# A change to a kernel

A Trainium2 kernel in raw Bass. Each change is traced through the code before it is run; then its result is given, and at the end why.

## The inputs

From the reference program:

~~~python
kernel_name = 'mk_adaln_ffn_d2_seqx_r4_0bfec2'
~~~

The reference program's inputs, by name, type and shape:

~~~text
x: float32 [64, 64, 1024]
cond_128: float32 [64, 128]
fside_S_0: float32 [64]
L0_cond_weight: float32 [64, 16, 9]
L0_cond_c_weight: float32 [64, 128]
L0_ffn_base_w: float32 [1024, 1024]
L0_ffn_base_b: float32 [1024]
L0_ffn_A: float32 [64, 1024]
L0_ffn_B: float32 [16, 1024, 64]
L0_ffn_router_w: float32 [16, 1024]
L1_cond_W0: float32 [128, 128]
L1_cond_b0: float32 [128]
L1_cond_W1: float32 [128, 128]
L1_cond_b1: float32 [128]
L1_cond_W2: float32 [128, 8]
L1_cond_b2: float32 [8]
L1_cond_weight: float32 [8, 64, 64, 1]
L1_cond_bias_k: float32 [8, 64]
L1_ffn_base_W: float32 [1024, 1024]
L1_ffn_gate_W: float32 [28, 1024]
L1_ffn_lora_A: float32 [28, 8, 1024]
L1_ffn_lora_B: float32 [28, 1024, 8]
~~~

## The kernel

This version passes the check below. Parts that the changes do not touch are left out, as marked.

~~~python
from contextlib import ExitStack
import concourse.bass as bass
from concourse import mybir
F32 = mybir.dt.float32
F32R = mybir.dt.float32r
U32 = mybir.dt.uint32
ALU = mybir.AluOpType
ACT = mybir.ActivationFunctionType
AX = mybir.AxisListType
P = 128
NS, C, L = 64, 64, 1024
TILES = NS * C // P
HALF = 512
GROUPS, CI, TAPS, PAD = 4, 16, 9, 4
BLK = 8
NB = L // BLK
NG = 2 * GROUPS
KC = L // P
E0, R0 = 16, 64
AR = R0 + E0
E1, R1 = 28, 8
ER1 = E1 * R1
K1 = ER1 // 2
GC = E1 + ER1
MIX = 8
EPS = 1e-6
SCALE0, SCALE1 = 32.0 / 64.0, 16.0 / 8.0
LO = BLK - 1
SLOTS = 3 * BLK - 1
ROUTE = 10
B0, B1 = 3 * P, HALF
def base_columns(b, width):
    return slice(min(b * width, L), min((b + 1) * width, L))
# ... lines 34 to 36 left out
PREP_A = 3 * KC
PREP = PREP_A + 2 * KC
def build(nc, x, cond, side, conv_w, ctx_w, w0, bias0, loraA0, loraB0, router, cW0, cb0, cW1, cb1,
          cW2, cb2, mix_w, mix_b, w1, gate, loraA1, loraB1, out):
    ctx = ExitStack()
    with ctx:
        def sem(name):
            return ctx.enter_context(nc.semaphore(name))
        def sb(stack, name, shape, dt=F32):
            return stack.enter_context(nc.sbuf_tensor(name, shape, dt))
        bank = [ctx.enter_context(nc.psum_tensor(n, [P, HALF], F32))
                for n in ("z0", "z1", "z2", "c0", "c1", "t0", "t1", "prep")]
        z = bank[0:3]
        cp = bank[3:5]
        tp = bank[5:7]
        prepp = bank[7]
        def scratch(name, shape):
            return nc.dram_tensor(name, shape, F32, kind="Internal").ap()
        x1_dram = scratch("x1_dram", [TILES * P, L])
        att_dram = scratch("att_dram", [2, TILES, MIX])
# ... lines 57 to 59 left out
        ident = sb(ctx, "ident", [P, P])
# ... lines 61 to 64 left out
        xb = [sb(ctx, f"xb{u}", [P, L]) for u in range(2)]
        att = sb(ctx, "att", [NS, MIX])
        cbT = sb(ctx, "cbT", [P, TILES, GROUPS, 2])
        mbT = sb(ctx, "mbT", [P, TILES, 1])
        mixT = sb(ctx, "mixT", [P, MIX, C])
        attb = sb(ctx, "attb", [P, TILES, MIX])
        lg = sb(ctx, "lg", [P, 32])
        top8 = sb(ctx, "top8", [P, 8])
# ... lines 73 to 90 left out
        pro = ExitStack()
        w0nat = sb(pro, "w0nat", [P, KC, L])
        arnat = sb(pro, "arnat", [AR, L])
        traw = sb(pro, "traw", [P, 2, BLK, C])
# ... lines 95 to 106 left out
        cbias = [sb(pro, f"cbias{j}", [P, 1]) for j in range(2)]
        w2 = sb(pro, "w2", [P, MIX])
        b2b = sb(pro, "b2b", [NS, MIX])
        mixbias = sb(pro, "mixbias", [MIX, 2, C])
        hid = [sb(pro, f"hid{j}", [P, NS]) for j in range(2)]
        attT = sb(pro, "attT", [MIX, NS])
        astat = sb(pro, "astat", [NS, 4])
        pro.close()
        bh = sb(s0, "bh", [P, KC, L], F32R)
        bl = sb(s0, "bl", [P, KC, L], F32R)
        s0b = ExitStack()
        th = sb(s0b, "th", [P, 2, GROUPS, BLK, CI], F32R)
# ... lines 119 to 125 left out
        x8l = sb(s0b, "x8l", [P, NG, NB + 1], F32R)
        mid = sb(s0b, "mid", [P, L])
        bnat_stack = ExitStack()
        bnat = [sb(bnat_stack, f"bnat{j}", [P, 2, BLK, R0]) for j in range(2)]
        bnat_stack.close()
        hTh = sb(s0b, "hTh", [P, KC, P], F32R)
        hTl = sb(s0b, "hTl", [P, KC, P], F32R)
        w1nat = sb(s0b, "w1nat", [64, HALF])
        lbnat = sb(s0b, "lbnat", [64, E1, R1])
        gnat = sb(s0b, "gnat", [E1, 64])
        lanat = sb(s0b, "lanat", [K1, 2, 64])
        stage = [sb(s0b, f"stage_{s}", [P, 508], F32R) for s in ("hi", "lo")]
# ... lines 138 to 160 left out
        id_zero, id_ready, iota_ready = sem("id_zero"), sem("id_ready"), sem("iota_ready")
        pads_ready, taps_zero, ones_ready = sem("pads_ready"), sem("taps_zero"), sem("ones_ready")
        w0_in = [sem(f"w0_in{j}") for j in range(KC)]
        b_in = [sem(f"b_in{j}") for j in range(2)]
        b_ready = [sem(f"b_ready{j}") for j in range(2)]
        ar_in, c_in, ctxw_in, side_in = sem("ar_in"), sem("c_in"), sem("ctxw_in"), sem("side_in")
        mlp_in, mixw_in, conv_in, bias0_in = sem("mlp_in"), sem("mixw_in"), sem("conv_in"), sem("bias0_in")
        condT_ps, condT_sb, rep_ready, ctx_ps, cbT_ready = (sem(n) for n in ("condT_ps", "condT_sb", "rep_ready", "ctx_ps", "cbT_ready"))
        hid_ps, hid_ready = sem("hid_ps"), sem("hid_ready")
        att_ps, att_max, att_exp, att_ready, att_stored = (sem(n) for n in ("att_ps", "att_max", "att_exp", "att_ready", "att_stored"))
        attT_ps, attT_sb, mb_ps, mbT_ready = (sem(n) for n in ("attT_ps", "attT_sb", "mb_ps", "mbT_ready"))
        attb_in = sem("attb_in")
        taps_ps, taps_sb, traw_in, th_ready, tl_ready = (sem(n) for n in ("taps_ps", "taps_sb", "traw_in", "th_ready", "tl_ready"))
        mixT_ps, mixT_ready = sem("mixT_ps"), sem("mixT_ready")
        prep_ps, prep_hi, prep_lo = sem("prep_ps"), sem("prep_hi"), sem("prep_lo")
        x_in = [sem(f"x_in{u}") for u in range(2)]
        xd_ready, x8_in, x8_hi, x8_lo = (sem(n) for n in ("xd_ready", "x8_in", "x8_hi", "x8_lo"))
        xb_ready = sem("xb_ready")
        w1_in, w1_ps, w1_hi, w1_lo, w1_stored = (sem(n) for n in ("w1_in", "w1_ps", "w1_hi", "w1_lo", "w1_stored"))
# ... lines 180 to 198 left out
        a0, a1 = layer("l0", 3), layer("l1", 2)
# ... lines 200 to 204 left out
        mprod_done, msum_done, mix_hi, mix_lo, mix_zero = (sem(n) for n in ("mprod_done", "msum_done", "mix_hi", "mix_lo", "mix_zero"))
# ... lines 206 to 217 left out
        lb_st = [d.rearrange("k p (i o) -> i p k o", o=64) for d in lb_dram]
        def row(ap, n):
            return ap.rearrange("(a n) -> a n", a=1).to_broadcast([n, ap.shape[0]])
        def pbank(q):
            return (tp[0], tp[1], cp[0], cp[1])[q % 4]
        def prep_places(w, b):
            for q in range(PREP_A):
                n, k = divmod(q, KC)
                yield w[n][:, k, :], pbank(q)[:, 0:W0B[n]]
            for q in range(PREP_A, PREP):
                k, hj = divmod(q - PREP_A, 2)
                yield (b[:, k, :].rearrange("q (p j) -> q j p", j=BLK)[:, 4 * hj:4 * hj + 4, :],
                       pbank(q)[:, :].rearrange("q (j p) -> q j p", p=P))
        def b_turn(k):
            return xb[k % 2][:, :].rearrange("p (j e r) -> p j e r", j=BLK, e=2)
        def y_places(s, y, b):
            if s is a0:
                return (y[:, :, C * b:C * (b + 1)].rearrange("p j (g c) -> p g j c", c=CI),
                        tp[b][:, :].rearrange("p (g j c) -> p g j c", g=GROUPS, c=CI))
            return y[:, 4 * b:4 * b + 4, :], tp[b][:, :].rearrange("p (k r) -> p k r", r=P)
        block = ctx.enter_context(nc.Block())
        @block.sync
        def _(sp):
            def load_x(i, u):
                sp.dma_start(xin[u][:, :], x_t[2 * i + u]).then_inc(x_in[u], 16)
            def spread_x(t, first=False):
                sp.wait_ge(xd_ready, t + 1)
                if not first:
                    sp.wait_ge(a0.c_ps[1], t)
                for n in range(NG):
                    sp.dma_start(x8[:, n, :], xd[CI * n:CI * (n + 1), :, :]).then_inc(x8_in, 16)
            def load_w1(i, u):
                sp.dma_start(w1nat[:, :], w1_t[u, i]).then_inc(w1_in, 16)
                if u == 0:
                    with nc.allow_non_contiguous_dma(reason="rank-8 rows"):
                        sp.dma_start(lbnat[:, :, :], lb_t[i]).then_inc(w1_in, 32)
                else:
                    sp.dma_start(gnat[:, :], gate_t[i]).then_inc(w1_in, 16)
                    sp.dma_start(lanat[:, :, :], la_t[i]).then_inc(w1_in, 16)
            def store_w1(i, u, t):
                for s, done in ((0, w1_hi), (1, w1_lo)):
                    sp.wait_ge(done, t + 1)
                    src = stage[s][:, :].bitcast(F32)
                    sp.dma_start(w1_st[s][u, i], src[:, 0:256].rearrange("p (k o) -> p k o", o=64))\
                      .then_inc(w1_stored, 16)
                    if u == 0:
                        sp.dma_start(lb_st[s][i], src[0:K1, 256:384].rearrange("p (k o) -> p k o", o=64))\
                          .then_inc(w1_stored, 16)
                    else:
                        sp.dma_start(g_st[s][i], src[0:64, 256:256 + GC]).then_inc(w1_stored, 16)
            def store_x1(i, u):
                for b in range(3):
                    sp.wait_ge(a0.z_out[b], 2 * i + u + 1)
                sp.dma_start(x1_t[2 * i + u], xb[u][:, :]).then_inc(x1_stored[u], 16)
# ... lines 272 to 284 left out
            sp.dma_start(w2[:, :], cW2).then_inc(mlp_in, 16)
            sp.dma_start(b2b[:, :], row(cb2, NS)).then_inc(mlp_in, 16)
            for s in range(2):
                sp.dma_start(mixbias[:, s, :], mix_b).then_inc(mlp_in, 16)
            mixw_v = mix_w.rearrange("k o i a -> (k o) (i a)").rearrange("(j p) i -> p j i", p=P)
            for s in range(2):
                sp.dma_start(mixnat[:, :, s, :], mixw_v).then_inc(mixw_in, 16)
            for j in range(KC):
                if j >= 2:
                    sp.wait_ge(b_ready[j % 2], j // 2)
                sp.dma_start(bnat[j % 2][:, :, :, :],
                             loraB0[2 * j:2 * j + 2].rearrange("e (p j) r -> p e j r", j=BLK)).then_inc(b_in[j % 2], 16)
                if j == 1:
                    sp.dma_start(bias0b[:, :], row(bias0, P)).then_inc(bias0_in, 16)
                    load_x(0, 1)
                    load_w1(0, 0)
            sp.wait_ge(att_ready, 1)
            sp.dma_start(att_dram.rearrange("s t k -> t s k"), att[:, :]).then_inc(att_stored, 16)
            sp.wait_ge(att_stored, 16)
            for s in range(2):
                sp.dma_start(attb[64 * s:64 * (s + 1), :, :].rearrange("p t k -> p (t k)"),
                             row(att_dram[s].rearrange("t k -> (t k)"), 64)).then_inc(attb_in, 16)
            def step0(i, u, first=False, prefetch=True):
                t = 2 * i + u
                if first:
                    spread_x(1)
                if prefetch:
                    sp.wait_ge(xd_ready, t + 1)
                    sp.wait_ge(xb_ready, t + 1)
                    load_x(i + 1, u)
                if not first:
                    spread_x(t + 1)
                sp.wait_ge(w1_ps, t + 1)
                load_w1(i + u, 1 - u)
                store_w1(i, u, t)
                store_x1(i, u)
            step0(0, 0, first=True)
            step0(0, 1)
            with sp.Fori(1, TILES // 2 - 1) as i:
                step0(i, 0)
                step0(i, 1)
            step0(TILES // 2 - 1, 0, prefetch=False)
            n = TILES // 2 - 1
            def load_x1(i, u):
                sp.dma_start(xin[u][:, :], x1_t[2 * i + u]).then_inc(x1_in[u], 16)
# ... lines 330 to 337 left out
            def load_back(b, s):
                src = g_dram[s] if b == 2 else w1_dram[s][:, base_columns(b, B1)]
                sp.dma_start((w1h, w1l)[s][b][:, :, :].bitcast(F32), src.rearrange("(k p) c -> p k c", p=P))\
                  .then_inc(w1_back[b], 16)
# ... lines 342 to 356 left out
            def step1(i, u, prefetch=True):
                t = 2 * i + u
                for b in range(2):
                    sp.wait_ge(a1.z_out[b], t + 1)
                if prefetch:
                    load_x1(i + 1, u)
                sp.dma_start(out_t[t], xb[u][:, :]).then_inc(out_stored[u], 16)
# ... lines 364 to 372 left out
        def _(pool):
# ... lines 374 to 376 left out
            nc.gpsimd.affine_select(out=ident[:, :], in_=ident[:, :], compare_op=ALU.not_equal, fill=1.0,
                                    base=0, pattern=[[-1, P]], channel_multiplier=1).then_inc(id_ready, 1)
            nc.gpsimd.memset(taps[:, :, :], 0.0).then_inc(taps_zero, 1)
            nc.gpsimd.iota(iota[:, :], pattern=[[1, 32]], base=0, channel_multiplier=0,
                           allow_small_or_imprecise_dtypes=True).then_inc(iota_ready, 1)
            nc.gpsimd.memset(xd[:, 0:PAD, 0:1], 0.0).then_inc(pads_ready, 1)
            nc.gpsimd.memset(xd[:, PAD:BLK, NB:NB + 1], 0.0).then_inc(pads_ready, 1)
            for w in range(2):
                pool.wait_ge(th_ready, w + 1)
                nc.gpsimd.tensor_tensor(tl[:, w, :, :, :], traw[:, w, :, :].rearrange("p j (g c) -> p g j c", c=CI),
                                        th[:, w, :, :, :], ALU.subtract).then_inc(tl_ready, 1)
            for k in range(0, KC, 2):
                pool.wait_ge(b_in[0], 16 * (k // 2 + 1))
                if k >= 2:
                    pool.wait_ge(prep_ps, PREP_A + 2 * (k - 1))
                nc.gpsimd.tensor_copy(b_turn(k).rearrange("p j e r -> p e j r"), bnat[0][:, :, :, :])\
                  .then_inc(b_ready[0], 1)
            pool.wait_ge(bias0_in, 16)
            pool.wait_ge(prep_ps, PREP)
            def residual(i, u, first=False):
                pool.wait_ge(x_in[u], 16 * (i + 1))
                if not first:
                    pool.wait_ge(x1_stored[u], 16 * i)
                nc.gpsimd.tensor_tensor(xb[u][:, :], xin[u][:, :], bias0b[:, :], ALU.add).then_inc(xb_ready, 1)
            residual(0, 0, first=True)
            residual(0, 1, first=True)
# ... lines 403 to 406 left out
        def _(act):
            def copy(o, i_):
                return nc.scalar.activation(o, i_, ACT.Copy)
# ... lines 410 to 415 left out
            def blocks(i, u):
                act.wait_ge(x_in[u], 16 * i + 16)
                v = xin[u][:, :].rearrange("p (m j) -> p j m", j=BLK)
                copy(xd[:, PAD:BLK, 0:NB], v[:, 0:PAD, :])
                copy(xd[:, 0:PAD, 1:NB + 1], v[:, PAD:BLK, :]).then_inc(xd_ready, 1)
            def x8_high(t):
                act.wait_ge(x8_in, 128 * t + 128)
                copy(x8h[:, :, :], x8[:, :, :]).then_inc(x8_hi, 1)
            def y_high(s, t, b):
                act.wait_ge(s.y_ps[b], t + 1)
                copy(*y_places(s, yh, b)).then_inc(s.y_hi[b], 1)
            def exps(s, t):
                act.wait_ge(s.route, ROUTE * t + 3)
                if s is a0:
                    nc.scalar.activation(ex[:, 0:E0], lg[:, 0:E0], ACT.Exp, bias=negm[:, :],
                                         accum_out=exsum[:, :]).then_inc(s.exp, 1)
                else:
                    copy(ex[:, 0:1], negm[:, :]).then_inc(s.exp, 1)
                nc.scalar.activation(e12[:, :], top8[:, 0:2], ACT.Exp, bias=negm[:, :],
                                     accum_out=e12sum[:, :]).then_inc(s.exp, 1)
            high = list(prep_places(w0h, bh))
            def prep_high(first, end):
                for q in range(first, end):
                    act.wait_ge(prep_ps, q + 1)
                    copy(*high[q]).then_inc(prep_hi, 1)
            def hidden(j):
                act.wait_ge(hid_ps, j + 1)
                nc.scalar.activation(hid[j][:, :], z[0][:, NS * j:NS * (j + 1)], ACT.Gelu,
                                     bias=cbias[j][:, :]).then_inc(hid_ready, 1)
            act.wait_ge(taps_zero, 1)
            act.wait_ge(taps_ps, 1)
            copy(taps[:, LO:LO + 8, :], z[0][0:CI, :].rearrange("p (k o) -> p k o", o=C)).then_inc(taps_sb, 1)
            copy(taps[:, LO + 8, :], z[1][0:CI, 0:C]).then_inc(taps_sb, 1)
            act.wait_ge(pads_ready, 2)
            blocks(0, 0)
            prep_high(0, 2)
            act.wait_ge(traw_in, 16 * 2)
            for w in range(2):
                copy(th[:, w, :, :, :], traw[:, w, :, :].rearrange("p j (g c) -> p g j c", c=CI)).then_inc(th_ready, 1)
            prep_high(2, 8)
            act.wait_ge(condT_ps, 2)
            copy(condT[:, :], prepp[:, 0:NS]).then_inc(condT_sb, 1)
            copy(ctxrep[:, :, :, :], prepp[:, NS:NS + C].rearrange("p (g c) -> p g c", c=CI).unsqueeze(2)
                 .to_broadcast([P, GROUPS, BLK, CI])).then_inc(rep_ready, 1)
            act.wait_ge(side_in, 16)
            copy(siderep[:, :, :, :], siderow[:, :].rearrange("p (g c) -> p g c", c=CI).unsqueeze(2)
                 .to_broadcast([1, GROUPS, BLK, CI])).then_inc(rep_ready, 1)
            prep_high(8, 12)
            x8_high(0)
            prep_high(12, 16)
            act.wait_ge(mlp_in, 16 * 8)
            hidden(0)
            prep_high(16, 18)
            hidden(1)
            act.wait_ge(mixT_ps, 1)
            copy(mixT[:, :, :], z[1][:, :].rearrange("p (k o) -> p k o", o=C)).then_inc(mixT_ready, 1)
            prep_high(18, PREP_A)
            act.wait_ge(att_max, 3)
            nc.scalar.activation(att[:, :], lg[0:NS, 0:MIX], ACT.Exp, bias=astat[:, 1:2],
                                 accum_out=astat[:, 2:3]).then_inc(att_exp, 1)
            def regroup(k):
                act.wait_ge(b_in[1], 16 * (k // 2 + 1))
                if k >= 2:
                    act.wait_ge(prep_ps, PREP_A + 2 * (k - 1))
                copy(b_turn(k).rearrange("p j e r -> p e j r"), bnat[1][:, :, :, :]).then_inc(b_ready[1], 1)
            regroup(1)
            y_high(a0, 0, 0)
            y_high(a0, 0, 1)
            def x1_high(i, u):
                act.wait_ge(x1_in[u], 16 * i + 16)
                copy(x1h[:, :], xin[u][:, :]).then_inc(x1_hi, 1)
            def mix_high(t):
                act.wait_ge(msum_done, t + 1)
                for s in range(2):
                    q = slice(64 * s, 64 * (s + 1))
                    copy(mixh[q, q], msum[q, :]).then_inc(mix_hi, 1)
            def mixed_out(t):
                for b in range(2):
                    act.wait_ge(a1.c_ps[b], t + 1)
                    act.wait_ge(mbrow_ready, t + 1)
                    nc.scalar.activation(mid1[:, HALF * b:HALF * (b + 1)], cp[b][:, :], ACT.Identity,
                                         bias=mbrow[:, :]).then_inc(a1.c_out[b], 1)
            def step0(i, u, first=False, last=False):
                t = 2 * i + u
                if not last:
                    act.wait_ge(x8_in, 128 * t + 128)
                    blocks(i + u, 1 - u)
                else:
                    act.wait_ge(a0.c_ps[1], TILES)
                    act.wait_ge(mix_zero, 2)
                    mix_high(0)
                    x1_high(0, 0)
                if first:
                    for k in range(KC):
                        prep_high(PREP_A + 2 * k, PREP_A + 2 * k + 2)
                        if k % 2 and k + 2 < KC:
                            regroup(k + 2)
                exps(a0, t)
                if not last:
                    act.wait_ge(a0.c_ps[1], t + 1)
                    x8_high(t + 1)
                if not first:
                    act.wait_ge(w1_stored, 64 * t)
                act.wait_ge(w1_ps, t + 1)
                copy(stage[0][:, 0:256], prepp[:, 0:256])
                if u == 0:
                    copy(stage[0][0:K1, 256:384], prepp[0:K1, 256:384]).then_inc(w1_hi, 1)
                else:
                    copy(stage[0][0:64, 256:256 + GC], prepp[0:64, 256:256 + GC]).then_inc(w1_hi, 1)
                for b in range(2):
                    act.wait_ge(a0.hT_ps, 2 * t + b + 1)
                    copy(hTh[:, 4 * b:4 * b + 4, :], tp[b][:, :].rearrange("p (k r) -> p k r", r=P))\
                        .then_inc(a0.hT_hi, 1)
                if not last:
                    y_high(a0, t + 1, 0)
                    y_high(a0, t + 1, 1)
                else:
                    mixed_out(0)
                    y_high(a1, 0, 0)
                    y_high(a1, 0, 1)
# ... lines 536 to 562 left out
        def _(dve):
            V = nc.vector
            def x8_low(t):
                dve.wait_ge(x8_hi, t + 1)
                V.tensor_tensor(x8l[:, :, :], x8[:, :, :], x8h[:, :, :], ALU.subtract).then_inc(x8_lo, 1)
            def conv_out(t):
                for b in range(2):
                    dve.wait_ge(a0.c_ps[b], t + 1)
                    v = [a[:, :].rearrange("p (g s m) -> p g s m", g=2, s=2)
                         for a in (mid[:, HALF * b:HALF * (b + 1)], cp[b])]
                    V.tensor_tensor(v[0], v[1], cbT[:, t, 2 * b:2 * b + 2, :].unsqueeze(3)
                                    .to_broadcast([P, 2, 2, NB]), ALU.add).then_inc(a0.c_out[b], 1)
            def y_low(s, t):
                for b in range(2):
                    dve.wait_ge(s.y_hi[b], t + 1)
                    o, v = y_places(s, yl, b)
                    V.tensor_tensor(o, v, y_places(s, yh, b)[0], ALU.subtract).then_inc(s.y_lo[b], 1)
            def routing(s, t, projected, first, experts, scale):
                r = s.route
                def after(k):
                    dve.wait_ge(r, ROUTE * t + k)
# ... lines 584 to 606 left out
            def spread0(t):
                routing(a0, t, base_done[2], SM0 + R0, E0, SCALE0)
                V.tensor_tensor(comb[:, 0:E0], comb1[:, 0:E0], comb2[:, 0:E0], ALU.add).then_inc(a0.hx, 1)
                dve.wait_ge(a0.hx, 2 * t + 1)
                V.tensor_tensor(mid[:, :].rearrange("p (e r) -> p e r", r=R0),
                                z[2][:, SM0:SM0 + R0].unsqueeze(1).to_broadcast([P, E0, R0]),
                                comb[:, 0:E0].unsqueeze(2).to_broadcast([P, E0, R0]), ALU.mult).then_inc(a0.hx, 1)
            def spread1(t):
                routing(a1, t, small_done, SM1, E1, SCALE1)
                V.tensor_tensor(comb[:, 0:E1], comb1[:, 0:E1], comb2[:, 0:E1], ALU.add).then_inc(a1.hx, 1)
                dve.wait_ge(a1.hx, 2 * t + 1)
                V.tensor_tensor(hx1[:, :].rearrange("p (e r) -> p e r", r=R1),
                                z[2][:, SM1 + E1:SM1 + GC].rearrange("p (e r) -> p e r", r=R1),
                                comb[:, 0:E1].unsqueeze(2).to_broadcast([P, E1, R1]), ALU.mult).then_inc(a1.hx, 1)
            high, low = list(prep_places(w0h, bh)), list(prep_places(w0l, bl))
            def prep_low(first, end):
                for q in range(first, end):
                    dve.wait_ge(prep_hi, q + 1)
                    V.tensor_tensor(low[q][0], low[q][1], high[q][0], ALU.subtract).then_inc(prep_lo, 1)
            prep_low(0, 12)
            x8_low(0)
            prep_low(12, 16)
            dve.wait_ge(ctx_ps, 1)
            V.tensor_copy(cbT[:, :, :, :].rearrange("p t g s -> p g t s"),
                          z[2][:, 0:GROUPS * NS].rearrange("p (g t s) -> p g t s", g=GROUPS, s=2)).then_inc(cbT_ready, 1)
            prep_low(16, 20)
            dve.wait_ge(mlp_in, 16 * 8)
            dve.wait_ge(att_ps, 1)
            V.tensor_tensor(lg[0:NS, 0:MIX], prepp[0:NS, 256:256 + MIX], b2b[:, :], ALU.add).then_inc(att_max, 1)
            dve.wait_ge(att_max, 1)
            V.tensor_reduce(astat[:, 0:1], lg[0:NS, 0:MIX], AX.X, ALU.max).then_inc(att_max, 1)
            dve.wait_ge(att_max, 2)
            V.tensor_scalar(astat[:, 1:2], astat[:, 0:1], -1.0, None, ALU.mult).then_inc(att_max, 1)
# ... lines 640 to 643 left out
            dve.wait_ge(att_max, 4)
            V.tensor_scalar(att[:, :], att[:, :], astat[:, 3:4], None, ALU.mult).then_inc(att_ready, 1)
            y_low(a0, 0)
            dve.wait_ge(attT_ps, 1)
            V.tensor_copy(attT[:, :], prepp[0:MIX, 320:320 + NS]).then_inc(attT_sb, 1)
            dve.wait_ge(mb_ps, 1)
            mv = prepp[:, 384:384 + NS].rearrange("p (t s) -> p t s", s=2)
            for s in range(2):
                q = slice(64 * s, 64 * (s + 1))
                V.tensor_copy(mbT[q, :, 0], mv[q, :, s]).then_inc(mbT_ready, 1)
            dve.wait_ge(iota_ready, 1)
            def x1_low(u, t):
                dve.wait_ge(x1_hi, t + 1)
                V.tensor_tensor(x1l[:, :], xin[u][:, :], x1h[:, :], ALU.subtract).then_inc(x1_lo, 1)
            def mix(t):
                V.tensor_copy(mbrow[:, :], mbT[:, t, :]).then_inc(mbrow_ready, 1)
                V.tensor_tensor(mprod[:, :, :], mixT[:, :, :],
                                attb[:, t, :].unsqueeze(2).to_broadcast([P, MIX, C]), ALU.mult).then_inc(mprod_done, 1)
                dve.wait_ge(mprod_done, t + 1)
                V.tensor_reduce(msum[:, :], mprod[:, :, :].rearrange("p k o -> p o k"), AX.X, ALU.add)\
                    .then_inc(msum_done, 1)
                dve.wait_ge(mix_hi, 2 * t + 2)
                for s in range(2):
                    q = slice(64 * s, 64 * (s + 1))
                    V.tensor_tensor(mixl[q, q], msum[q, :], mixh[q, q], ALU.subtract).then_inc(mix_lo, 1)
            def step0(i, u, first=False, last=False):
                t = 2 * i + u
                if first:
                    prep_low(PREP_A, PREP)
                if last:
                    dve.wait_ge(a0.c_ps[1], TILES)
                    dve.wait_ge(xb_ready, TILES)
                    dve.wait_ge(mixT_ready, 1)
                    dve.wait_ge(attb_in, 32)
                    dve.wait_ge(mbT_ready, 2)
                    for m in (mixh, mixl):
                        V.memset(m[:, :].bitcast(U32), 0).then_inc(mix_zero, 1)
                    dve.wait_ge(mix_zero, 2)
                    mix(0)
                    x1_low(0, 0)
                spread0(t)
                if not last:
                    x8_low(t + 1)
                dve.wait_ge(w1_hi, t + 1)
                V.tensor_tensor(stage[1][:, 0:256], prepp[:, 0:256], stage[0][:, 0:256], ALU.subtract)
                if u == 0:
                    q, w = slice(0, K1), slice(256, 384)
                else:
                    q, w = slice(0, 64), slice(256, 256 + GC)
                V.tensor_tensor(stage[1][q, w], prepp[q, w], stage[0][q, w], ALU.subtract).then_inc(w1_lo, 1)
                for b in range(2):
                    dve.wait_ge(a0.hT_hi, 2 * t + b + 1)
                    V.tensor_tensor(hTl[:, 4 * b:4 * b + 4, :], tp[b][:, :].rearrange("p (k r) -> p k r", r=P),
                                    hTh[:, 4 * b:4 * b + 4, :], ALU.subtract).then_inc(a0.hT_lo, 1)
                if not last:
                    conv_out(t + 1)
                dve.wait_ge(xb_ready, t + 1)
                def residual(b):
                    dve.wait_ge(a0.z_ps[b], t + 1)
                    w = base_columns(b, B0)
                    o = xb[u][:, w]
                    V.tensor_tensor(o, z[b][:, 0:w.stop - w.start], o, ALU.add).then_inc(a0.z_out[b], 1)
                residual(2)
                if last:
                    y_low(a1, 0)
                else:
                    y_low(a0, t + 1)
                residual(0)
                residual(1)
# ... lines 713 to 748 left out
        def _(pe):
            T = nc.tensor
            def three(o, ah, al, wh, wl, start, stop, **kw):
                T.matmul(o, ah, wh, start=start, stop=False, **kw)
                T.matmul(o, al, wh, start=False, stop=False, **kw)
                return T.matmul(o, ah, wl, start=False, stop=stop, **kw)
            def over_y(b, wh, wl):
                for k in range(KC):
                    mm = three(z[b][:, 0:wh[b].shape[2]], yh[:, k, :], yl[:, k, :], wh[b][:, k, :], wl[b][:, k, :],
                               k == 0, False, skip_group_check=True)
                return mm
            def over_h(s, b, width, hh, hl, wh, wl):
                w = base_columns(b, width)
                for k in range(hh.shape[1]):
                    mm = three(z[b][:, 0:w.stop - w.start], hh[:, k, :], hl[:, k, :], wh[:, k, w], wl[:, k, w],
                               False, k == hh.shape[1] - 1, skip_group_check=True)
                mm.then_inc(s.z_ps[b], 1)
            def conv(t):
                pe.wait_ge(x8_hi, t + 1)
                pe.wait_ge(x8_lo, t + 1)
                for b in range(2):
                    for g in (2 * b, 2 * b + 1):
                        o = cp[b][:, 2 * NB * (g % 2):2 * NB * (g % 2 + 1)].rearrange("p (s m) -> p s m", s=2)
                        for w in range(2):
                            ah, al = (a[:, w, g, :, :].rearrange("p j c -> p (j c)") for a in (th, tl))
                            vh, vl = (a[:, g:g + GROUPS + 1:GROUPS, w:w + NB] for a in (x8h, x8l))
                            mm = three(o, ah, al, vh, vl, w == 0, w == 1)
                    mm.then_inc(a0.c_ps[b], 1)
            def turn_conv(t):
                for b in range(2):
                    pe.wait_ge(a0.c_out[b], t + 1)
                for n in range(2):
                    for g in range(GROUPS):
                        mm = T.transpose(tp[n][:, P * g:P * (g + 1)], mid[:, NB * (2 * g + n):NB * (2 * g + n + 1)],
                                         ident[:, :])
                    mm.then_inc(a0.y_ps[n], 1)
# ... lines 785 to 839 left out
            pe.wait_ge(tl_ready, 2)
            pe.wait_ge(prep_lo, PREP_A)
            conv(0)
            turn_conv(0)
            def turn_b(first, end):
                for q in range(PREP_A + 2 * first, PREP_A + 2 * end):
                    k, hj = divmod(q - PREP_A, 2)
                    if q >= PREP_A + 2:
                        pe.wait_ge(prep_lo, q - 3)
                    if hj == 0:
                        pe.wait_ge(b_ready[k % 2], k // 2 + 1)
                    for j in range(4 * hj, 4 * hj + 4):
                        mm = T.transpose(pbank(q)[:, P * (j % 4):P * (j % 4) + P], b_turn(k)[:, j, :, :].rearrange("p e r -> p (e r)"),
                                         ident[:, :])
                    mm.then_inc(prep_ps, 1)
            pe.wait_ge(att_ready, 1)
            T.transpose(prepp[0:MIX, 320:320 + NS], att[:, :], ident[0:NS, 0:NS]).then_inc(attT_ps, 1)
            pe.wait_ge(attT_sb, 1)
            T.matmul(prepp[:, 384:384 + NS], mixbias[:, :, :].rearrange("p s c -> p (s c)"), attT[:, :],
                     start=True, stop=True).then_inc(mb_ps, 1)
            turn_b(0, 1)
            def w1_pieces(t, u):
                for k in range(4):
                    T.transpose(prepp[:, 64 * k:64 * (k + 1)], w1nat[:, P * k:P * (k + 1)], ident[0:64, 0:64])
                if u == 0:
                    for k in range(2):
                        e = E1 // 2
                        mm = T.transpose(prepp[0:K1, 256 + 64 * k:320 + 64 * k],
                                         lbnat[:, e * k:e * (k + 1), :].rearrange("p e r -> p (e r)"),
                                         ident[0:64, 0:64])
                else:
                    T.transpose(prepp[0:64, 256:256 + E1], gnat[:, :], ident[0:E1, 0:E1])
                    for k in range(2):
                        c0 = 256 + E1 + K1 * k
                        mm = T.transpose(prepp[0:64, c0:c0 + K1], lanat[:, k, :], ident[0:K1, 0:K1])
                mm.then_inc(w1_ps, 1)
            def mixing(t):
                pe.wait_ge(x1_hi, t + 1)
                pe.wait_ge(x1_lo, t + 1)
                pe.wait_ge(mix_lo, 2 * t + 2)
                for b in range(2):
                    w = slice(HALF * b, HALF * (b + 1))
                    three(cp[b][:, :], mixh[:, :], mixl[:, :], x1h[:, w], x1l[:, w], True, True)\
                        .then_inc(a1.c_ps[b], 1)
            def turn_mixed(t):
                for b in range(2):
                    pe.wait_ge(a1.c_out[b], t + 1)
                    for k in range(4):
                        mm = T.transpose(tp[b][:, P * k:P * (k + 1)], mid1[:, P * (4 * b + k):P * (4 * b + k + 1)],
                                         ident[:, :])
                    mm.then_inc(a1.y_ps[b], 1)
            def step0(t, u, first=False, last=False):
                for b in range(2):
                    pe.wait_ge(a0.y_hi[b], t + 1)
                    pe.wait_ge(a0.y_lo[b], t + 1)
                if first:
                    pe.wait_ge(cbT_ready, 1)
                    pe.wait_ge(mixT_ready, 1)
                else:
                    pe.wait_ge(a0.z_out[2], t)
                over_y(2, w0h, w0l).then_inc(base_done[2], 1)
                if first:
                    turn_b(1, 4)
                    pe.wait_ge(mbT_ready, 2)
                pe.wait_ge(w1_in, 48 * t + 48)
                if not first:
                    pe.wait_ge(w1_lo, t)
                    pe.wait_ge(a0.z_out[0], t)
                over_y(0, w0h, w0l).then_inc(base_done[0], 1)
                if first:
                    turn_b(4, 6)
                w1_pieces(t, u)
                if not first:
                    pe.wait_ge(a0.z_out[1], t)
                over_y(1, w0h, w0l).then_inc(base_done[1], 1)
                if first:
                    turn_b(6, 8)
                    pe.wait_ge(prep_lo, PREP)
                pe.wait_ge(a0.hx, 2 * t + 2)
                for b in range(2):
                    for k in range(4):
                        mm = T.transpose(tp[b][:, P * k:P * (k + 1)], mid[:, P * (4 * b + k):P * (4 * b + k + 1)],
                                         ident[:, :])
                    mm.then_inc(a0.hT_ps, 1)
                if last:
                    mixing(0)
                else:
                    conv(t + 1)
                pe.wait_ge(a0.hT_lo, 2 * t + 2)
                over_h(a0, 2, B0, hTh, hTl, bh, bl)
                if last:
                    turn_mixed(0)
                else:
                    turn_conv(t + 1)
                over_h(a0, 0, B0, hTh, hTl, bh, bl)
                over_h(a0, 1, B0, hTh, hTl, bh, bl)
# ... lines 936 to 979 left out
_INS = ['x', 'cond_128', 'fside_S_0', 'L0_cond_weight', 'L0_cond_c_weight', 'L0_ffn_base_w', 'L0_ffn_base_b',
# ... lines 981 to 983 left out
def kernel(**inputs):
# ... lines 985 to 990 left out
    for name in _INS:
        a = _np.ascontiguousarray(inputs[name])
        arrays[f"in_{name}_dram"] = a
        args.append(nc.dram_tensor(f"in_{name}_dram", a.shape, _mybir.dt.from_np(a.dtype), kind="ExternalInput").ap())
    args.append(nc.dram_tensor("out_0_dram", (NS, C, L), F32, kind="ExternalOutput").ap())
# ... lines 996 to 999 left out
~~~

## The check

Each version is built for the chip and then run in the instruction-level simulator with its race detector on. The run must end, and the outputs must be finite and agree with the reference within bounds. A version can fail by a data race, a semaphore race, a deadlock, NaN or inf, wrong values, a read of memory that it has not written, or a refusal by the build. The simulator fills memory that was never written with NaN and refuses most reads of bytes that still belong to an earlier tile.

## Change 1, to the kernel above

~~~diff
--- before.py
+++ after.py
@@ -66,6 +66,8 @@
         att = sb(ctx, "att", [NS, MIX])
         cbT = sb(ctx, "cbT", [P, TILES, GROUPS, 2])
         mbT = sb(ctx, "mbT", [P, TILES, 1])
+        mixbias = sb(ctx, "mixbias", [MIX, 2, C])
+        attT = sb(ctx, "attT", [MIX, NS])
         mixT = sb(ctx, "mixT", [P, MIX, C])
         attb = sb(ctx, "attb", [P, TILES, MIX])
         lg = sb(ctx, "lg", [P, 32])
@@ -107,9 +109,7 @@
         cbias = [sb(pro, f"cbias{j}", [P, 1]) for j in range(2)]
         w2 = sb(pro, "w2", [P, MIX])
         b2b = sb(pro, "b2b", [NS, MIX])
-        mixbias = sb(pro, "mixbias", [MIX, 2, C])
         hid = [sb(pro, f"hid{j}", [P, NS]) for j in range(2)]
-        attT = sb(pro, "attT", [MIX, NS])
         astat = sb(pro, "astat", [NS, 4])
         pro.close()
         bh = sb(s0, "bh", [P, KC, L], F32R)
@@ -126,8 +126,9 @@
         x8l = sb(s0b, "x8l", [P, NG, NB + 1], F32R)
         mid = sb(s0b, "mid", [P, L])
         bnat_stack = ExitStack()
-        bnat = [sb(bnat_stack, f"bnat{j}", [P, 2, BLK, R0]) for j in range(2)]
+        bnat = [sb(bnat_stack, f"bnat{j}", [P, BLK, 2, R0]) for j in range(2)]
         bnat_stack.close()
+        bnat += [xb[j].ap().rearrange("p (j e r) -> p j e r", j=BLK, e=2) for j in range(2)]
         hTh = sb(s0b, "hTh", [P, KC, P], F32R)
         hTl = sb(s0b, "hTl", [P, KC, P], F32R)
         w1nat = sb(s0b, "w1nat", [64, HALF])
@@ -161,8 +162,7 @@
         id_zero, id_ready, iota_ready = sem("id_zero"), sem("id_ready"), sem("iota_ready")
         pads_ready, taps_zero, ones_ready = sem("pads_ready"), sem("taps_zero"), sem("ones_ready")
         w0_in = [sem(f"w0_in{j}") for j in range(KC)]
-        b_in = [sem(f"b_in{j}") for j in range(2)]
-        b_ready = [sem(f"b_ready{j}") for j in range(2)]
+        b_in = [sem(f"b_in{j}") for j in range(4)]
         ar_in, c_in, ctxw_in, side_in = sem("ar_in"), sem("c_in"), sem("ctxw_in"), sem("side_in")
         mlp_in, mixw_in, conv_in, bias0_in = sem("mlp_in"), sem("mixw_in"), sem("conv_in"), sem("bias0_in")
         condT_ps, condT_sb, rep_ready, ctx_ps, cbT_ready = (sem(n) for n in ("condT_ps", "condT_sb", "rep_ready", "ctx_ps", "cbT_ready"))
@@ -219,7 +219,7 @@
         def row(ap, n):
             return ap.rearrange("(a n) -> a n", a=1).to_broadcast([n, ap.shape[0]])
         def pbank(q):
-            return (tp[0], tp[1], cp[0], cp[1])[q % 4]
+            return (tp[0], tp[1], cp[0], cp[1])[(q if q < PREP_A else q - PREP_A + 2) % 4]
         def prep_places(w, b):
             for q in range(PREP_A):
                 n, k = divmod(q, KC)
@@ -228,8 +228,6 @@
                 k, hj = divmod(q - PREP_A, 2)
                 yield (b[:, k, :].rearrange("q (p j) -> q j p", j=BLK)[:, 4 * hj:4 * hj + 4, :],
                        pbank(q)[:, :].rearrange("q (j p) -> q j p", p=P))
-        def b_turn(k):
-            return xb[k % 2][:, :].rearrange("p (j e r) -> p j e r", j=BLK, e=2)
         def y_places(s, y, b):
             if s is a0:
                 return (y[:, :, C * b:C * (b + 1)].rearrange("p j (g c) -> p g j c", c=CI),
@@ -290,20 +288,14 @@
             for s in range(2):
                 sp.dma_start(mixnat[:, :, s, :], mixw_v).then_inc(mixw_in, 16)
             for j in range(KC):
-                if j >= 2:
-                    sp.wait_ge(b_ready[j % 2], j // 2)
-                sp.dma_start(bnat[j % 2][:, :, :, :],
-                             loraB0[2 * j:2 * j + 2].rearrange("e (p j) r -> p e j r", j=BLK)).then_inc(b_in[j % 2], 16)
+                if j >= 4:
+                    sp.wait_ge(prep_ps, PREP_A + 2 * (j - 3))
+                sp.dma_start(bnat[j % 4][:, :, :, :], loraB0[2 * j:2 * j + 2].rearrange("e (p j) r -> p j e r", j=BLK))\
+                  .then_inc(b_in[j % 4], 16)
                 if j == 1:
                     sp.dma_start(bias0b[:, :], row(bias0, P)).then_inc(bias0_in, 16)
                     load_x(0, 1)
                     load_w1(0, 0)
-            sp.wait_ge(att_ready, 1)
-            sp.dma_start(att_dram.rearrange("s t k -> t s k"), att[:, :]).then_inc(att_stored, 16)
-            sp.wait_ge(att_stored, 16)
-            for s in range(2):
-                sp.dma_start(attb[64 * s:64 * (s + 1), :, :].rearrange("p t k -> p (t k)"),
-                             row(att_dram[s].rearrange("t k -> (t k)"), 64)).then_inc(attb_in, 16)
             def step0(i, u, first=False, prefetch=True):
                 t = 2 * i + u
                 if first:
@@ -319,6 +311,12 @@
                 store_w1(i, u, t)
                 store_x1(i, u)
             step0(0, 0, first=True)
+            sp.wait_ge(att_ready, 1)
+            sp.dma_start(att_dram.rearrange("s t k -> t s k"), att[:, :]).then_inc(att_stored, 16)
+            sp.wait_ge(att_stored, 16)
+            for s in range(2):
+                sp.dma_start(attb[64 * s:64 * (s + 1), :, :].rearrange("p t k -> p (t k)"),
+                             row(att_dram[s].rearrange("t k -> (t k)"), 64)).then_inc(attb_in, 16)
             step0(0, 1)
             with sp.Fori(1, TILES // 2 - 1) as i:
                 step0(i, 0)
@@ -385,12 +383,6 @@
                 pool.wait_ge(th_ready, w + 1)
                 nc.gpsimd.tensor_tensor(tl[:, w, :, :, :], traw[:, w, :, :].rearrange("p j (g c) -> p g j c", c=CI),
                                         th[:, w, :, :, :], ALU.subtract).then_inc(tl_ready, 1)
-            for k in range(0, KC, 2):
-                pool.wait_ge(b_in[0], 16 * (k // 2 + 1))
-                if k >= 2:
-                    pool.wait_ge(prep_ps, PREP_A + 2 * (k - 1))
-                nc.gpsimd.tensor_copy(b_turn(k).rearrange("p j e r -> p e j r"), bnat[0][:, :, :, :])\
-                  .then_inc(b_ready[0], 1)
             pool.wait_ge(bias0_in, 16)
             pool.wait_ge(prep_ps, PREP)
             def residual(i, u, first=False):
@@ -448,11 +440,7 @@
             copy(taps[:, LO + 8, :], z[1][0:CI, 0:C]).then_inc(taps_sb, 1)
             act.wait_ge(pads_ready, 2)
             blocks(0, 0)
-            prep_high(0, 2)
-            act.wait_ge(traw_in, 16 * 2)
-            for w in range(2):
-                copy(th[:, w, :, :, :], traw[:, w, :, :].rearrange("p j (g c) -> p g j c", c=CI)).then_inc(th_ready, 1)
-            prep_high(2, 8)
+            prep_high(0, 8)
             act.wait_ge(condT_ps, 2)
             copy(condT[:, :], prepp[:, 0:NS]).then_inc(condT_sb, 1)
             copy(ctxrep[:, :, :, :], prepp[:, NS:NS + C].rearrange("p (g c) -> p g c", c=CI).unsqueeze(2)
@@ -461,8 +449,11 @@
             copy(siderep[:, :, :, :], siderow[:, :].rearrange("p (g c) -> p g c", c=CI).unsqueeze(2)
                  .to_broadcast([1, GROUPS, BLK, CI])).then_inc(rep_ready, 1)
             prep_high(8, 12)
+            act.wait_ge(traw_in, 16 * 2)
+            for w in range(2):
+                copy(th[:, w, :, :, :], traw[:, w, :, :].rearrange("p j (g c) -> p g j c", c=CI)).then_inc(th_ready, 1)
+            prep_high(12, 16)
             x8_high(0)
-            prep_high(12, 16)
             act.wait_ge(mlp_in, 16 * 8)
             hidden(0)
             prep_high(16, 18)
@@ -473,12 +464,6 @@
             act.wait_ge(att_max, 3)
             nc.scalar.activation(att[:, :], lg[0:NS, 0:MIX], ACT.Exp, bias=astat[:, 1:2],
                                  accum_out=astat[:, 2:3]).then_inc(att_exp, 1)
-            def regroup(k):
-                act.wait_ge(b_in[1], 16 * (k // 2 + 1))
-                if k >= 2:
-                    act.wait_ge(prep_ps, PREP_A + 2 * (k - 1))
-                copy(b_turn(k).rearrange("p j e r -> p e j r"), bnat[1][:, :, :, :]).then_inc(b_ready[1], 1)
-            regroup(1)
             y_high(a0, 0, 0)
             y_high(a0, 0, 1)
             def x1_high(i, u):
@@ -495,25 +480,7 @@
                     act.wait_ge(mbrow_ready, t + 1)
                     nc.scalar.activation(mid1[:, HALF * b:HALF * (b + 1)], cp[b][:, :], ACT.Identity,
                                          bias=mbrow[:, :]).then_inc(a1.c_out[b], 1)
-            def step0(i, u, first=False, last=False):
-                t = 2 * i + u
-                if not last:
-                    act.wait_ge(x8_in, 128 * t + 128)
-                    blocks(i + u, 1 - u)
-                else:
-                    act.wait_ge(a0.c_ps[1], TILES)
-                    act.wait_ge(mix_zero, 2)
-                    mix_high(0)
-                    x1_high(0, 0)
-                if first:
-                    for k in range(KC):
-                        prep_high(PREP_A + 2 * k, PREP_A + 2 * k + 2)
-                        if k % 2 and k + 2 < KC:
-                            regroup(k + 2)
-                exps(a0, t)
-                if not last:
-                    act.wait_ge(a0.c_ps[1], t + 1)
-                    x8_high(t + 1)
+            def w1_high(t, u, first=False):
                 if not first:
                     act.wait_ge(w1_stored, 64 * t)
                 act.wait_ge(w1_ps, t + 1)
@@ -522,6 +489,27 @@
                     copy(stage[0][0:K1, 256:384], prepp[0:K1, 256:384]).then_inc(w1_hi, 1)
                 else:
                     copy(stage[0][0:64, 256:256 + GC], prepp[0:64, 256:256 + GC]).then_inc(w1_hi, 1)
+            def step0(i, u, first=False, last=False):
+                t = 2 * i + u
+                if not last:
+                    act.wait_ge(x8_in, 128 * t + 128)
+                    blocks(i + u, 1 - u)
+                else:
+                    w1_high(t, u)
+                    act.wait_ge(a0.c_ps[1], TILES)
+                    act.wait_ge(mix_zero, 2)
+                    mix_high(0)
+                    x1_high(0, 0)
+                if first:
+                    prep_high(PREP_A, PREP - 4)
+                exps(a0, t)
+                if first:
+                    prep_high(PREP - 4, PREP)
+                if not last:
+                    act.wait_ge(a0.c_ps[1], t + 1)
+                    x8_high(t + 1)
+                if not last:
+                    w1_high(t, u, first)
                 for b in range(2):
                     act.wait_ge(a0.hT_ps, 2 * t + b + 1)
                     copy(hTh[:, 4 * b:4 * b + 4, :], tp[b][:, :].rearrange("p (k r) -> p k r", r=P))\
@@ -623,12 +611,11 @@
                 for q in range(first, end):
                     dve.wait_ge(prep_hi, q + 1)
                     V.tensor_tensor(low[q][0], low[q][1], high[q][0], ALU.subtract).then_inc(prep_lo, 1)
-            prep_low(0, 12)
-            x8_low(0)
-            prep_low(12, 16)
+            prep_low(0, 16)
             dve.wait_ge(ctx_ps, 1)
             V.tensor_copy(cbT[:, :, :, :].rearrange("p t g s -> p g t s"),
                           z[2][:, 0:GROUPS * NS].rearrange("p (g t s) -> p g t s", g=GROUPS, s=2)).then_inc(cbT_ready, 1)
+            x8_low(0)
             prep_low(16, 20)
             dve.wait_ge(mlp_in, 16 * 8)
             dve.wait_ge(att_ps, 1)
@@ -644,13 +631,6 @@
             dve.wait_ge(att_max, 4)
             V.tensor_scalar(att[:, :], att[:, :], astat[:, 3:4], None, ALU.mult).then_inc(att_ready, 1)
             y_low(a0, 0)
-            dve.wait_ge(attT_ps, 1)
-            V.tensor_copy(attT[:, :], prepp[0:MIX, 320:320 + NS]).then_inc(attT_sb, 1)
-            dve.wait_ge(mb_ps, 1)
-            mv = prepp[:, 384:384 + NS].rearrange("p (t s) -> p t s", s=2)
-            for s in range(2):
-                q = slice(64 * s, 64 * (s + 1))
-                V.tensor_copy(mbT[q, :, 0], mv[q, :, s]).then_inc(mbT_ready, 1)
             dve.wait_ge(iota_ready, 1)
             def x1_low(u, t):
                 dve.wait_ge(x1_hi, t + 1)
@@ -666,11 +646,29 @@
                 for s in range(2):
                     q = slice(64 * s, 64 * (s + 1))
                     V.tensor_tensor(mixl[q, q], msum[q, :], mixh[q, q], ALU.subtract).then_inc(mix_lo, 1)
+            def w1_low(t, u):
+                dve.wait_ge(w1_hi, t + 1)
+                V.tensor_tensor(stage[1][:, 0:256], prepp[:, 0:256], stage[0][:, 0:256], ALU.subtract)
+                if u == 0:
+                    q, w = slice(0, K1), slice(256, 384)
+                else:
+                    q, w = slice(0, 64), slice(256, 256 + GC)
+                V.tensor_tensor(stage[1][q, w], prepp[q, w], stage[0][q, w], ALU.subtract).then_inc(w1_lo, 1)
             def step0(i, u, first=False, last=False):
                 t = 2 * i + u
                 if first:
-                    prep_low(PREP_A, PREP)
+                    prep_low(PREP_A, PREP_A + 2)
+                    dve.wait_ge(attT_ps, 1)
+                    V.tensor_copy(attT[:, :], prepp[0:MIX, 320:320 + NS]).then_inc(attT_sb, 1)
+                    prep_low(PREP_A + 2, PREP_A + 8)
+                    dve.wait_ge(mb_ps, 1)
+                    mv = prepp[:, 384:384 + NS].rearrange("p (t s) -> p t s", s=2)
+                    for s in range(2):
+                        q = slice(64 * s, 64 * (s + 1))
+                        V.tensor_copy(mbT[q, :, 0], mv[q, :, s]).then_inc(mbT_ready, 1)
+                    prep_low(PREP_A + 8, PREP - 4)
                 if last:
+                    w1_low(t, u)
                     dve.wait_ge(a0.c_ps[1], TILES)
                     dve.wait_ge(xb_ready, TILES)
                     dve.wait_ge(mixT_ready, 1)
@@ -682,15 +680,12 @@
                     mix(0)
                     x1_low(0, 0)
                 spread0(t)
+                if first:
+                    prep_low(PREP - 4, PREP)
                 if not last:
                     x8_low(t + 1)
-                dve.wait_ge(w1_hi, t + 1)
-                V.tensor_tensor(stage[1][:, 0:256], prepp[:, 0:256], stage[0][:, 0:256], ALU.subtract)
-                if u == 0:
-                    q, w = slice(0, K1), slice(256, 384)
-                else:
-                    q, w = slice(0, 64), slice(256, 256 + GC)
-                V.tensor_tensor(stage[1][q, w], prepp[q, w], stage[0][q, w], ALU.subtract).then_inc(w1_lo, 1)
+                if not last:
+                    w1_low(t, u)
                 for b in range(2):
                     dve.wait_ge(a0.hT_hi, 2 * t + b + 1)
                     V.tensor_tensor(hTl[:, 4 * b:4 * b + 4, :], tp[b][:, :].rearrange("p (k r) -> p k r", r=P),
@@ -847,18 +842,17 @@
                     if q >= PREP_A + 2:
                         pe.wait_ge(prep_lo, q - 3)
                     if hj == 0:
-                        pe.wait_ge(b_ready[k % 2], k // 2 + 1)
+                        pe.wait_ge(b_in[k % 4], 16 * (k // 4 + 1))
                     for j in range(4 * hj, 4 * hj + 4):
-                        mm = T.transpose(pbank(q)[:, P * (j % 4):P * (j % 4) + P], b_turn(k)[:, j, :, :].rearrange("p e r -> p (e r)"),
+                        mm = T.transpose(pbank(q)[:, P * (j % 4):P * (j % 4) + P], bnat[k % 4][:, j, :, :].rearrange("p e r -> p (e r)"),
                                          ident[:, :])
                     mm.then_inc(prep_ps, 1)
-            pe.wait_ge(att_ready, 1)
-            T.transpose(prepp[0:MIX, 320:320 + NS], att[:, :], ident[0:NS, 0:NS]).then_inc(attT_ps, 1)
-            pe.wait_ge(attT_sb, 1)
-            T.matmul(prepp[:, 384:384 + NS], mixbias[:, :, :].rearrange("p s c -> p (s c)"), attT[:, :],
-                     start=True, stop=True).then_inc(mb_ps, 1)
             turn_b(0, 1)
-            def w1_pieces(t, u):
+            def await_w1(t, first=False):
+                pe.wait_ge(w1_in, 48 * t + 48)
+                if not first:
+                    pe.wait_ge(w1_lo, t)
+            def w1_pieces(u):
                 for k in range(4):
                     T.transpose(prepp[:, 64 * k:64 * (k + 1)], w1nat[:, P * k:P * (k + 1)], ident[0:64, 0:64])
                 if u == 0:
@@ -889,6 +883,9 @@
                                          ident[:, :])
                     mm.then_inc(a1.y_ps[b], 1)
             def step0(t, u, first=False, last=False):
+                if last:
+                    await_w1(t)
+                    w1_pieces(u)
                 for b in range(2):
                     pe.wait_ge(a0.y_hi[b], t + 1)
                     pe.wait_ge(a0.y_lo[b], t + 1)
@@ -899,16 +896,22 @@
                     pe.wait_ge(a0.z_out[2], t)
                 over_y(2, w0h, w0l).then_inc(base_done[2], 1)
                 if first:
+                    pe.wait_ge(att_ready, 1)
+                    T.transpose(prepp[0:MIX, 320:320 + NS], att[:, :], ident[0:NS, 0:NS]).then_inc(attT_ps, 1)
                     turn_b(1, 4)
+                    pe.wait_ge(attT_sb, 1)
+                    T.matmul(prepp[:, 384:384 + NS], mixbias[:, :, :].rearrange("p s c -> p (s c)"), attT[:, :],
+                             start=True, stop=True).then_inc(mb_ps, 1)
                     pe.wait_ge(mbT_ready, 2)
-                pe.wait_ge(w1_in, 48 * t + 48)
+                if not last:
+                    await_w1(t, first)
                 if not first:
-                    pe.wait_ge(w1_lo, t)
                     pe.wait_ge(a0.z_out[0], t)
                 over_y(0, w0h, w0l).then_inc(base_done[0], 1)
                 if first:
                     turn_b(4, 6)
-                w1_pieces(t, u)
+                if not last:
+                    w1_pieces(u)
                 if not first:
                     pe.wait_ge(a0.z_out[1], t)
                 over_y(1, w0h, w0l).then_inc(base_done[1], 1)
~~~

### Trace

1. The diff in order.
   - `mixbias`, `attT`: moved from `pro` to `ctx`, 512 + 256 bytes.
   - `bnat`: order (j, e, r), ring of four: two old slots plus `xb[0]`, `xb[1]`.
   - `b_in`: four semaphores; `b_ready` gone.
   - `pbank`: B pieces start at `cp[0]`; `b_turn` gone.
   - SP: B loads wait on `prep_ps`; att store and broadcast come after the first `step0`.
   - Pool and ACT: regroup copies removed.
   - ACT: `th` copies later, `x8_high(0)` after piece 15, `w1_high` split out and first in the last step, pieces 36..39 after `exps`.
   - DVE: `cbT` before `x8_low(0)`; attT and mbT copies inside the first step; `w1_low` split out; pieces 36..39 after `spread0`.
   - PE: `b_in` waits, att transpose and bias matmul inside `step0`, `w1_pieces` first in the last step.

2. Why would the two small tensors move? `bh` (32 KiB) takes the place of `w0nat`, and `bl` follows over the rest of `pro`. `prep_low(24..)` now runs before attT and mbT are finished. In `ctx` nothing overlays them. `mixbias` is filled under `mlp_in`; DVE waits for 128 before computing att, and PE waits `att_ready` before the matmul. `attT` is written by DVE and PE waits `attT_sb`.

3. Other `pro` readers against early B pieces: Pool reads `traw` for `tl`, and PE waits `tl_ready` 2 before any B turn. `b2b` and `astat` are last used by DVE before it writes over them in `bl`: its `att_max` waits cover `b2b`, and `attT_ps`, which PE raises behind `att_ready`, covers `astat`; ACT's use of `astat` is ordered by `att_exp`. `hid` feeds `att_ps`, which DVE has waited on. No overlap remains open in the printed lines.

4. B ring by hand. j=0..3 load slots 0,1,`xb[0]`,`xb[1]` with no wait. j=4 waits `prep_ps` 26, which is q=24,25, i.e. k=0 turned. j=5 waits 28, j=6 waits 30, j=7 waits 32. Each is the last turn of the slot's earlier k. PE waits `b_in[k % 4]` at 16 for k=0..3 and 32 for k=4..7; each semaphore has one load in flight. The Trainium skill's DMA page says that the full 16 means all data landed, which holds here.

5. Does anything else touch the ring's bytes? Pool's `residual` writes `xb` only after `prep_ps` PREP=40, when both slots have been turned. Slots 0 and 1 share bytes with `hTh`, `hTl` (4096 bytes each); ACT writes `hTh` after `hT_ps`, which PE raises after k=7. DVE follows `hT_hi`.

6. Layout: `loraB0[...]` as `p j e r` fills [128,8,2,64]; PE reads `[:, j, :, :]` as 128 contiguous elements, e major. That equals the old `b_turn` view. The source has three dims once `p` and `j` merge, as many as before. Is this refused? Runs of 64 floats are contiguous in the last dim, partitions are dim 0 on the SBUF side. The Trainium skill does not state a dim limit; a residual build risk.

7. PSUM banks. q=24,25 go to `cp[0]`,`cp[1]`; `turn_conv(0)` already waited `c_out`, so DVE has read them. q=26,27 go to `tp[0]`,`tp[1]`, after `step0` waits `y_hi`, `y_lo` 1. q=28 reuses `cp[0]` and waits `prep_lo` 25, exactly piece 24 read. q=38 is `tp[0]`, waits 35, piece 34 read. hT transposes and `conv(1)` come after `prep_lo` 40. ACT and DVE read one bank in turn through `prep_hi`.

8. Does the first step deadlock? PE: `over_y(2)`, att transpose, q=26..31. q=30 needs `prep_lo` 27, so DVE must pass its `attT_ps` wait, already raised. Then `attT_sb`, matmul; DVE finishes pieces to 31 (needs `prep_ps` 32, issued before the matmul), then copies mbT and raises `mbT_ready` 2. PE goes on to q=32..35; q=35 needs 32, present.

9. ACT takes pieces to 35, then `exps`, which needs DVE's routing; DVE reaches it after piece 35. q=39 needs `prep_lo` 36, given before `spread0`. ACT then takes 36..39, DVE the same after `spread0`; PE waits 40 and `hx` 2. No cycle. SP stands in the B loop until `prep_ps` 32, which needs `att_ready` and `w1`-free work only; `load_x(0, 1)` and `load_w1(0, 0)` went out at j=1. `spread_x(1)` follows and ACT waits for it only at `x8_high(1)`.

10. `prepp`: the att transpose writes columns 320..383 after DVE read 256..263 before `att_ready`. The matmul waits `attT_sb`, and `w1_pieces` waits `mbT_ready` 2. No two engines meet in that bank.

11. Prologue order: `cbT` waits `ctx_ps`, which depends on ACT's `rep_ready` after piece 7; `turn_w0` is left out. `th` comes after piece 11, from `traw` whose chain starts at `taps_sb`, raised earlier. `x8_high(0)` needs `xd_ready` 1, raised first. PE's `conv(0)` waits all of these.

12. Middle trip, t=5: PE waits `w1_in` 288, `w1_lo` 5; ACT waits `w1_stored` 320 = 64·5, `w1_ps` 6. The order is the old one. Last, t=31: PE needs `w1_in` 1536, loaded in SP's t=30 step, and `w1_lo` 31, from DVE's step 30. ACT waits `w1_stored` 1984, whose stores follow `w1_hi`, `w1_lo` 31. DVE waits `w1_hi` 32. These do not depend on mixing, so moving them forward makes no cycle; SP's tail is left out, but its stores only become ready sooner.

13. att broadcast: `attb` is first read in `mix(0)` after `attb_in` 32; SP issues it in its second trip. `att` is not rewritten. SP's `att_stored` 16 orders the DRAM read.

14. Space: growth is 768 bytes at the peak of `ctx`; the total cannot be formed from printed lines. `xb[j].ap()` yields a 4-D view that the DMA and transpose slice; contiguous and F32. Semaphore count is unchanged: two added, two removed.

15. The riskiest new access is the DMA into `xb` and the reused slots; `prep_ps` 26..32 and Pool's `prep_ps` 40 close it. Left over are build risks only: the DMA source of step 6 and the added bytes. The forecast is that the version passes.

Verdict before the run: it passes the check (chance of passing: 77 in 100).

### Result

The version passed the check.

## Why change 1 passed

A near version failed with a data race:

~~~text
PsumBankConflict: PSUM bank conflict (core 0): Activation READ(t0) and the earlier PE WRITE(t0) both use PSUM bank 5, partitions 0-31, and nothing orders them: the earlier instruction is PE instruction #134 and engine Activation is only synchronized with PE instructions through #126.
Prior Instruction I-1818 :  PE Matmult out=[dt.float32@t0_set+384:[[512, 128], [1, 128]]] in=[dt.float32@ident_set:[[128, 128], [1, 128]], dt.float32@bnat0_set+384:[[1024, 128], [1, 128]]] start_tensor_calc=True stop_tensor_calc=True is_transpose=True tile_size=(128, 128) tile_position=(0, 0)  update:S[prep_ps]++1
[cut]
~~~

From that version to this one:

~~~diff
--- before.py
+++ after.py
@@ -220,5 +220,5 @@
             return ap.rearrange("(a n) -> a n", a=1).to_broadcast([n, ap.shape[0]])
         def pbank(q):
-            return (tp[0], tp[1], cp[0], cp[1])[q % 4]
+            return (tp[0], tp[1], cp[0], cp[1])[(q if q < PREP_A else q - PREP_A + 2) % 4]
         def prep_places(w, b):
             for q in range(PREP_A):
@@ -849,8 +849,9 @@
                     mm.then_inc(prep_ps, 1)
             turn_b(0, 1)
-            def w1_pieces(t, u, first=False):
+            def await_w1(t, first=False):
                 pe.wait_ge(w1_in, 48 * t + 48)
                 if not first:
                     pe.wait_ge(w1_lo, t)
+            def w1_pieces(u):
                 for k in range(4):
                     T.transpose(prepp[:, 64 * k:64 * (k + 1)], w1nat[:, P * k:P * (k + 1)], ident[0:64, 0:64])
@@ -884,5 +885,6 @@
             def step0(t, u, first=False, last=False):
                 if last:
-                    w1_pieces(t, u)
+                    await_w1(t)
+                    w1_pieces(u)
                 for b in range(2):
                     pe.wait_ge(a0.y_hi[b], t + 1)
@@ -902,4 +904,6 @@
                              start=True, stop=True).then_inc(mb_ps, 1)
                     pe.wait_ge(mbT_ready, 2)
+                if not last:
+                    await_w1(t, first)
                 if not first:
                     pe.wait_ge(a0.z_out[0], t)
@@ -908,5 +912,5 @@
                     turn_b(4, 6)
                 if not last:
-                    w1_pieces(t, u, first)
+                    w1_pieces(u)
                 if not first:
                     pe.wait_ge(a0.z_out[1], t)
~~~

The place where this could most easily have broken is the first B turn. The change removes the att transpose and its waits from in front of `turn_b(0, 1)`. Before, `pe.wait_ge(attT_sb, 1)` protected `tp`: DVE raised it only after `y_low(a0, 0)`, which waits `y_hi`, so ACT and DVE had both read the conv output there. Now PE runs from `turn_conv(0)` straight into pieces 24 and 25.

The new `pbank` sends piece 24 to index (24 - 24 + 2) % 4 = 2, `cp[0]`, and piece 25 to `cp[1]`. `turn_conv(0)` has already waited `a0.c_out`, so DVE has read both banks. Pieces 26 and 27 reach `tp` only after `step0` waits `a0.y_hi` and `a0.y_lo`.

The near version kept `[q % 4]`, which puts piece 24 in `tp[0]`. Its message names a PE write to `t0+384` from `bnat0_set+384` that updates `prep_ps`: j=3 of piece 24. The ACT read of `t0` is likely `y_high(a0, 0, 0)`, synchronized with PE only through #126.

The rule comes from the message and a skill page alike: two engines using one PSUM bank and quadrant must be ordered. The Trainium skill's PSUM page says that the chip reports such an overlap as an error and does not arbitrate.

The trace in hindsight. The forecast was right. Step 7 decided it: pieces 24 and 25 go to `cp`, which `c_out` frees, and pieces 26 and 27 follow `y_hi` and `y_lo`. It did not name the protection lost, the removed `attT_sb` wait.

Step 13 is false in "SP issues it in its second trip": the broadcast is issued after `step0(0, 0, first=True)` and before `step0(0, 1)`. Step 15 ranks the DMA into `xb` as riskiest; the near version failed at the bank of piece 24.

Step 11 rests partly on left-out PE and SP lines for `ctx_ps` and the `traw` chain. The pass settles, for this check, the doubt about the DMA source of step 6 and the space doubt of step 14.

To carry over. When a wait and its work move away from in front of a PE write into a shared PSUM bank, check whether that wait also ordered the bank's earlier readers, and recompute which bank each of the first writes now takes.
